# A change to a kernel

A Trainium2 kernel in raw Bass. Each change is traced through the code before it is run; then its result is given, and at the end why.

## The inputs

The reference program's inputs, by name, type and shape:

~~~text
dense_ctx: float32 [1024, 16]
ids: int32 [1024, 32]
tbl_0: float32 [1250, 64]
tbl_1: float32 [125000, 64]
tbl_2: float32 [12500, 64]
tbl_3: float32 [12500, 64]
tbl_4: float32 [1250, 64]
tbl_5: float32 [1000, 64]
tbl_6: float32 [1000, 64]
tbl_7: float32 [125000, 64]
tbl_8: float32 [1000, 64]
tbl_9: float32 [125000, 64]
tbl_10: float32 [12500, 64]
tbl_11: float32 [1250, 64]
tbl_12: float32 [1250, 64]
tbl_13: float32 [1250, 64]
tbl_14: float32 [1000, 64]
tbl_15: float32 [12500, 64]
tbl_16: float32 [1000, 64]
tbl_17: float32 [1250, 64]
tbl_18: float32 [1250, 64]
tbl_19: float32 [1250, 64]
tbl_20: float32 [1000, 64]
tbl_21: float32 [1250, 64]
tbl_22: float32 [1000, 64]
tbl_23: float32 [1000, 64]
tbl_24: float32 [12500, 64]
tbl_25: float32 [1000, 64]
tbl_26: float32 [1250, 64]
tbl_27: float32 [12500, 64]
tbl_28: float32 [1000, 64]
tbl_29: float32 [1250, 64]
tbl_30: float32 [1000, 64]
tbl_31: float32 [1000, 64]
W_top1: float32 [272, 512]
b_top1: float32 [512]
W_top2: float32 [512, 256]
b_top2: float32 [256]
W_top3: float32 [256, 1]
L0_rec_kernel: float32 [64, 496, 64]
L0_rec_W: float32 [256, 496]
L0_rec_b: float32 [256]
~~~

## The kernel

This version passes the check below.

~~~python
import itertools
import numpy as np
import concourse.bass as bass
from concourse import mybir
from contextlib import ExitStack
F32 = mybir.dt.float32
I32 = mybir.dt.int32
ALU = mybir.AluOpType
ACT = mybir.ActivationFunctionType
FIELDS, DIM, BATCH, DENSE = 32, 64, 1024, 16
P = 128
BLOCKS = FIELDS // 2
C_OUT, H1, H2 = 256, 512, 256
PASS_ROWS = (128, 256, 256, 256, 128)
NPASS = len(PASS_ROWS)
PASS_AT = [sum(PASS_ROWS[:p]) for p in range(NPASS)]
XT_AT = (0, 128, 384, 0, 256)
XT_AFTER = (None, None, None, 1, 1)
XT_ROWS = 640
HALF = 512
HALVES = BATCH // HALF
B_FIRST = 4
B_PLACES = (2, 6, 10, 13, 17, 20)
B_FIELDS = 4
def steps_of_a_pass():
    steps, b_steps = [], []
    def extra(kind, w):
        a = 8 * w
        e = a + 4
        even, odd = {
            "X": ((a + 2, (a, a + 1)), (e + 3, (e, e + 1))),
            "Y": ((e, (e + 2, e + 1)), (a + 1, (a, a + 3))),
            "Z": ((e + 2, (e + 1, e + 3)), (a + 3, (a, a + 2))),
        }[kind]
        return (kind, w, 4 * w + 3, even, odd)
    for n in range(1, BLOCKS):
        for m in range(n - n % 2):
            other = n >= B_FIRST and 2 * m < B_FIELDS
            (b_steps if other else steps).append(
                ("B" if other else "R", m, n, (2 * n, (2 * m, 2 * m + 1)), (2 * n + 1, (2 * m, 2 * m + 1))))
        if n % 8 == 7:
            steps += [extra("X", n // 4 - 1), extra("X", n // 4)]
        if n % 4 == 0:
            steps += [extra("Y", n // 4 - 1), extra("Z", n // 4 - 1)]
    steps += [extra("Y", 3), extra("Z", 3)]
    assert len(b_steps) == 4 * len(B_PLACES)
    out, quads = [], []
    for u in range(len(steps) // 4 + 1):
        for b, place in enumerate(B_PLACES):
            if place == u:
                out += b_steps[4 * b:4 * b + 4]
                quads += [len(steps) // 2 + 2 * b, len(steps) // 2 + 2 * b + 1]
        out += steps[4 * u:4 * u + 4]
        quads += [2 * u, 2 * u + 1][:len(steps[4 * u:4 * u + 4]) // 2]
    return out, quads
STEPS, QUADS = steps_of_a_pass()
NSTEPS = len(STEPS)
assert NSTEPS == FIELDS * (FIELDS - 1) // 8 and sorted(QUADS) == list(range(NSTEPS // 2))
MACROS = [(p, s, HALF // PASS_ROWS[p]) for p in range(NPASS) for s in range(0, NSTEPS, HALF // PASS_ROWS[p])]
NM = len(MACROS)
TBUFS = 3
PRODS = 8
QUARTERS = 4
Q_QUADS = 16
GROUP = 4
LAG = TBUFS
def is_b(i):
    return STEPS[MACROS[i][1]][0] == "B"
B_MACROS = [i for i in range(NM) if is_b(i)]
B_NUMBER = {i: b for b, i in enumerate(B_MACROS)}
SUM_MACROS = [i for i in range(NM) if not is_b(i)]
SUM_NUMBER = {i: n for n, i in enumerate(SUM_MACROS)}
BPRODS = 2
def quarter_of(i):
    p, s, _ = MACROS[i]
    return p, QUADS[s // 2] // Q_QUADS
def last_macro(p):
    return max(i for i in range(NM) if MACROS[i][0] == p)
def b_macros_until(p):
    return sum(1 for i in B_MACROS if MACROS[i][0] <= p)
def groups():
    out = []
    for key, members in itertools.groupby(SUM_MACROS, quarter_of):
        members = list(members)
        n = -(-len(members) // GROUP)
        cuts = [len(members) * k // n for k in range(n + 1)]
        out += [(key, members[a:b]) for a, b in zip(cuts, cuts[1:])]
        if key[1] == QUARTERS - 2 and quarter_of(SUM_MACROS[-1])[1] == key[1]:
            out.append(((key[0], QUARTERS - 1), []))
    return out
GROUP_QUARTERS, GROUPS = zip(*groups())
GROUP_OF = {i: g for g, members in enumerate(GROUPS) for i in members}
QUARTER_END = [g for g in range(len(GROUPS)) if GROUP_QUARTERS[g:g + 1] != GROUP_QUARTERS[g + 1:g + 2]]
SUMS_AT = [members[-1] + LAG if members else last_macro(p) + LAG + 1 for (p, _), members in zip(GROUP_QUARTERS, GROUPS)]
SUMS_BEHIND = {at: g for g, at in enumerate(SUMS_AT) if at < NM}
assert all(quarter_of(b) == (MACROS[b][0], QUARTERS - 1) for b in B_MACROS)
SUMS_LEFT = [g for g, at in enumerate(SUMS_AT) if at >= NM]
assert len(SUMS_BEHIND) + len(SUMS_LEFT) == len(GROUPS)
assert all(g in QUARTER_END for g in SUMS_LEFT) and len(SUMS_LEFT) <= 2
assert max(map(len, GROUPS)) + LAG <= PRODS
def pij_row(s, h, half):
    quad = QUADS[s // 2]
    return P * (quad // 16) + 32 * (2 * (s % 2) + h) + 2 * (quad % 16) + half
FREE_ROW, FREE_ROWS = 28, DENSE // 4
assert max(pij_row(s, 0, 1) for s in range(NSTEPS)) == P * (QUARTERS - 1) + 64 + FREE_ROW - 1
NB = NPASS * BLOCKS
GSLOTS = 7
B_BLOCKS = B_FIELDS // 2
def slot_of(b):
    p, n = b // BLOCKS, b % BLOCKS
    if n < B_BLOCKS:
        return GSLOTS + B_BLOCKS * (p % 2) + n
    return (p * (BLOCKS - B_BLOCKS) + n - B_BLOCKS) % GSLOTS
SLOT = [slot_of(b) for b in range(NB)]
BEFORE_IN_SLOT = [max((a for a in range(b) if SLOT[a] == SLOT[b]), default=None) for b in range(NB)]
def tiles_in(b):
    return PASS_ROWS[b // BLOCKS] // P
def landed(b):
    return sum(32 * tiles_in(i) for i in range(b + 1) if SLOT[i] == SLOT[b])
def needs(i):
    p, s, k = MACROS[i]
    return p * BLOCKS + max(STEPS[s + j][2] for j in range(k))
TURNED = BLOCKS
SINGLES = 8
EVENTS = [("w", 0), ("x", (0,)), ("w", 1), ("x", (1,)), ("x", (2,)), ("x", (3,)), ("x", (4,)), ("w", 2), ("x", (5,)),
          ("w", 3), ("x", (6,)), ("x", (7,))]
EVENTS += [("x", (b, b + 1)) for b in range(SINGLES, TURNED, 2)]
EVENT_OF = {b: e for e, (kind, bs) in enumerate(EVENTS) if kind == "x" for b in bs}
FOLDED = max(e for e, (kind, _) in enumerate(EVENTS) if kind != "x") + 1
YSLOTS = 4
def slot_count(b, each):
    return each * sum(1 for i in range(TURNED, b + 1) if i % YSLOTS == b % YSLOTS)
def event_places():
    lead, each, way = 5.5, 1.25, 6.5
    lands, at = [], lead
    for b in range(NB):
        at += 2 * tiles_in(b) * each
        lands.append(at)
    before, pre, post, e, pe, dve = {}, {}, {}, 0, 8.0, 8.0
    turns, turn, done, there = {}, TURNED, [], {}
    def due(e):
        return lands[EVENTS[e][1][-1]] if EVENTS[e][0] == "x" else 0
    for i in range(NM):
        ahead = needs(min(i + 6, NM - 1))
        while turn < NB and (turn <= ahead or (lands[turn] + 1 <= dve and not turns.get(i))):
            turns.setdefault(i, []).append(turn)
            dve = max(dve, lands[turn]) + 0.2 + 0.13 * tiles_in(turn)
            there[turn] = dve + way
            turn += 1
        while e < len(EVENTS) and e <= EVENT_OF.get(needs(i), -1):
            before.setdefault(i, []).append(e)
            pe = max(pe, due(e)) + 1.5
            e += 1
        pe = max([pe, there.get(needs(i), 0)] + done[-TBUFS:][:1] * (i >= TBUFS)) + 0.86
        dve = max(dve, pe + 0.2) + 1.14
        done.append(dve + 0.1)
        if i in SUMS_BEHIND:
            if e < len(EVENTS) and due(e) <= pe:
                pre.setdefault(i, []).append(e)
                pe += 0.6
                e += 1
            pe = max([pe] + [done[j] for j in GROUPS[SUMS_BEHIND[i]][-1:]]) + 0.43 * len(GROUPS[SUMS_BEHIND[i]]) + 0.28
            if e < len(EVENTS) and due(e) <= pe:
                post.setdefault(i, []).append(e)
                pe += 0.6
                e += 1
    assert e == len(EVENTS) and turn == NB
    return before, pre, post, turns
EVENTS_BEFORE, EVENTS_PRE, EVENTS_POST, TURNS_BEFORE = event_places()
PLACE = {EVENTS[e][1][-1]: i for i, es in EVENTS_BEFORE.items() for e in es if EVENTS[e][0] == "x"}
PLACE |= {EVENTS[e][1][-1]: i + 1 for at in (EVENTS_PRE, EVENTS_POST) for i, es in at.items() for e in es}
PLACE |= {b: i + 5 for i, bs in TURNS_BEFORE.items() for b in bs}
TURN_OF = {b: n for n, b in enumerate(range(TURNED, NB))}
MIX_USES = []
for p in range(NPASS):
    for w in range(4):
        uses = [i for i, (q, s, k) in enumerate(MACROS) if q == p
                and any(STEPS[s + j][0] in "YZ" and STEPS[s + j][1] == w for j in range(k))]
        MIX_USES.append((p, w, uses[0], uses[-1]))
MIX_AT = {}
for n, (p, w, first, _) in enumerate(MIX_USES):
    at = max(first - (4 if p else 1), PLACE[p * BLOCKS + 4 * w + 3], MIX_USES[n - 2][3] + 1 if n > 1 else 0)
    assert at <= first
    MIX_AT.setdefault(at, []).append(n)
B_RATE, B_LAG = 4, LAG
B_PARTS_AT, parts = {}, []
for i in range(NM):
    parts += [(i - B_LAG, part) for part in range(16 if i >= B_LAG and is_b(i - B_LAG) else 0)]
    B_PARTS_AT[i], parts = parts[:B_RATE], parts[B_RATE:]
B_PARTS_AT[NM - 1] += parts
assert not any(is_b(i) for i in range(NM - B_LAG, NM))
K_CHUNKS = [(0, 4), (4, 8)] + [(s, min(s + 12, NSTEPS)) for s in range(8, NSTEPS, 12)]
K_CHUNK_OF = {s: c for c, (a, b) in enumerate(K_CHUNKS) for s in range(a, b)}
K_HELD = {c: c - 2 for c in range(2, 2 + GSLOTS)}
WARM_UPS = {0: 6}
TOWER_LOADS = 3
def build(nc, dense_t, ids, tables, w_pair, b_pair, w1, w1t, b1, w2, b2, w3, kres_in, ident_in, sel_in, squares, out):
    ctx = ExitStack()
    with ctx:
        def sb(name, shape, dt=F32):
            return ctx.enter_context(nc.sbuf_tensor(name, shape, dt))
        def sem(name):
            return ctx.enter_context(nc.semaphore(name))
        xt = sb("xt", [P, BLOCKS, XT_ROWS])
        kres = sb("kres", [P, NSTEPS * P])
        prod = sb("prod", [P, PRODS, 2, 512])
        gathered = [sb(f"gathered{i}", [P, 2, P]) for i in range(GSLOTS)]
        xb = sb("xb", [P, 2, 2, B_BLOCKS, P])
        bprod = sb("bprod", [P, BPRODS, 2, 512])
        b_sums = sb("b_sums", [P, 2, 2, P])
        turned = sb("turned", [P, YSLOTS, 2, P])
        mixed = sb("mixed", [P, 2, 2, 2, max(PASS_ROWS)])
        pij = sb("pij", [P, QUARTERS, BATCH])
        w_eff = sb("w_eff", [P, QUARTERS, H1])
        w2_sb = sb("w2_sb", [P, 4, H2])
        w3_sb = sb("w3_sb", [P, 2])
        b2_sb = sb("b2_sb", [P, H2 // P])
        b_eff = sb("b_eff", [P, H1 // P])
        b1_sb = sb("b1_sb", [P, H1 // P])
        w1t_sb = sb("w1t_sb", [P, H1 // P, C_OUT])
        bp_sb = sb("bp_sb", [P, C_OUT])
        b_fold = sb("b_fold", [P, H1 // P])
        wide = sb("wide", [P, 3 * P])
        ident = wide[:, P:2 * P]
        sel = sb("sel", [P, 62])
        idx = sb("idx", [P, BATCH // P, FIELDS], I32)
        wp_sb = pij[:, 0:2, HALF:]
        w1_sb = pij[:, 2:4, HALF:]
        h1 = kres[:, 0:4 * BATCH].rearrange("p (c n) -> p c n", c=4)
        h2 = kres[:, 4 * BATCH:6 * BATCH].rearrange("p (c n) -> p c n", c=2)
        y_sb = kres[0:1, 6 * BATCH:7 * BATCH]
        t_ps = ctx.enter_context(nc.psum_tensor("t_ps", [P, TBUFS, 2, 512], F32))
        acc = ctx.enter_context(nc.psum_tensor("acc", [P, 512], F32))
        tp = ctx.enter_context(nc.psum_tensor("tp", [P, 512], F32))
        banks = [t_ps[:, (NM + i // 2) % TBUFS, i % 2, :] for i in range(2 * TBUFS)]
        def block_tile(b):
            if b % BLOCKS < B_BLOCKS:
                return xb[:, b // BLOCKS % 2, :, b % BLOCKS, :]
            return gathered[SLOT[b]][:]
        idx_in = sem("idx_in")
        ident_loaded = sem("ident_loaded")
        sel_in_sb = sem("sel_in_sb")
        idx_rest_in = sem("idx_rest_in")
        w_in = sem("w_in")
        bias_in = sem("bias_in")
        bias_steps = sem("bias_steps")
        k_in = [sem(f"k_in{c}") for c in range(len(K_CHUNKS))]
        block_in = [sem(f"block_in{i}") for i in range(GSLOTS + 2 * B_BLOCKS)]
        b_sums_clear = sem("b_sums_clear")
        b_summed = sem("b_summed")
        turned_ready = sem("turned_ready")
        out_moved = [sem(f"out_moved{i}") for i in range(YSLOTS)]
        moved = [sem(f"moved{i}") for i in range(YSLOTS)]
        tp_filled = sem("tp_filled")
        tp_stored = sem("tp_stored")
        mixed_ready = sem("mixed_ready")
        t_ready = sem("t_ready")
        prod_ready = sem("prod_ready")
        summed = sem("summed")
        pij_ready = sem("pij_ready")
        w_eff_in = sem("w_eff_in")
        dense_in = [sem(f"dense_in{p}") for p in range(NPASS)]
        tower_in = sem("tower_in")
        mm_done = sem("mm_done")
        act_done = sem("act_done")
        out_done = sem("out_done")
        block = ctx.enter_context(nc.Block())
        @block.sync
        def _(sp):
            def load_k(c):
                a, b = K_CHUNKS[c]
                sp.dma_start(kres[:, a * P:b * P], kres_in[:, a * P:b * P]).then_inc(k_in[c], 16)
            def free_rows(x, g):
                return x[32 * g + FREE_ROW:32 * g + 32, QUARTERS - 1, :]
            ids_at = ids.rearrange("(t p) f -> p t f", p=P)
            sp.dma_start(idx[:, 0, :], ids_at[:, 0, :]).then_inc(idx_in, 16)
            sp.dma_start(ident, ident_in).then_inc(ident_loaded, 16)
            load_k(0)
            load_k(1)
            sp.dma_start(idx[:, 1:, :], ids_at[:, 1:, :]).then_inc(idx_rest_in, 16)
            sp.dma_start(sel[:], sel_in).then_inc(sel_in_sb, 16)
            for c in range(2, len(K_CHUNKS)):
                if c in K_HELD:
                    sp.wait_ge(block_in[SLOT[K_HELD[c]]], landed(K_HELD[c]))
                load_k(c)
            for dst, src in ((w1t_sb[:], w1t.rearrange("p (m c) -> p m c", c=C_OUT)), (bp_sb[:], b_pair), (b1_sb[:], b1)):
                sp.dma_start(dst, src).then_inc(bias_in, 16)
            for dst, src in ((w2_sb[:], w2.rearrange("(c p) n -> p c n", p=P)), (w3_sb[:], w3), (b2_sb[:], b2)):
                sp.dma_start(dst, src).then_inc(tower_in, 16)
            sp.wait_ge(tp_stored, FOLDED)
            for g in range(4):
                row = C_OUT + FREE_ROWS * g
                sp.dma_start(free_rows(w_eff, g), w1[row:row + FREE_ROWS, :]).then_inc(w_eff_in, 16)
            def move_out(b):
                k = tiles_in(b)
                sp.wait_ge(turned_ready, TURN_OF[b] + 1)
                if b - YSLOTS >= TURNED:
                    sp.wait_ge(moved[b % YSLOTS], slot_count(b - YSLOTS, 16))
                for q in range(4):
                    sp.dma_start(squares[b % YSLOTS, :, :, 0:k, q, :].rearrange("k r t c -> r t k c"),
                                 turned[32 * q:32 * q + 32, b % YSLOTS, 0:k, :].rearrange("r t (k c) -> r t k c", k=4),
                                 ).then_inc(out_moved[b % YSLOTS], 16)
            def move_in(b):
                p, n = b // BLOCKS, b % BLOCKS
                if XT_AFTER[p] is not None and n == 0:
                    sp.wait_ge(prod_ready, last_macro(XT_AFTER[p]) + 1)
                sp.wait_ge(out_moved[b % YSLOTS], slot_count(b, 64))
                sp.dma_start(xt[:, n, XT_AT[p]:XT_AT[p] + PASS_ROWS[p]],
                             squares[b % YSLOTS, :, :, 0:tiles_in(b), :, :].rearrange("k r t q c -> (k r) (t q c)"),
                             ).then_inc(moved[b % YSLOTS], 16)
            def load_dense(p):
                sp.wait_ge(pij_ready, QUARTERS * (p + 1))
                rows = slice(PASS_AT[p], PASS_AT[p] + PASS_ROWS[p])
                for g in range(4):
                    sp.dma_start(free_rows(pij, g)[:, rows],
                                 dense_t[FREE_ROWS * g:FREE_ROWS * (g + 1), rows]).then_inc(dense_in[p], 16)
            for b in range(TURNED, NB):
                move_out(b)
                behind = int(tiles_in(b) == 1)
                if b - behind >= TURNED and tiles_in(b - behind) == tiles_in(b):
                    move_in(b - behind)
                if b % BLOCKS == 0 and b // BLOCKS >= 2:
                    load_dense(b // BLOCKS - 2)
            move_in(NB - 1)
            for p in range(NPASS - 2, NPASS):
                load_dense(p)
            sp.wait_ge(act_done, HALVES * (4 + 2 + 1))
            sp.dma_start(out, y_sb).then_inc(out_done, 16)
            sp.wait_ge(out_done, 16)
        @block.gpsimd
        def _(pool):
            pool.wait_ge(idx_in, 16)
            for b in range(NB):
                p, n = b // BLOCKS, b % BLOCKS
                if (p, n) == (1, 0):
                    pool.wait_ge(idx_rest_in, 16)
                a = BEFORE_IN_SLOT[b]
                if a is not None:
                    if a < TURNED:
                        pool.wait_ge(tp_filled, EVENT_OF[a] + 1)
                    else:
                        pool.wait_ge(turned_ready, TURN_OF[a] + 1)
                    if n < B_BLOCKS:
                        last = max(i for i in B_MACROS if MACROS[i][0] == a // BLOCKS)
                        pool.wait_ge(prod_ready, last + 1)
                for t in range(tiles_in(b)):
                    for half in range(2):
                        f = 2 * n + half
                        pool.indirect_dma_start(
                            out=block_tile(b)[:, t, DIM * half:DIM * (half + 1)], out_offset=None,
                            in_=tables[f],
                            in_offset=bass.IndirectOffsetOnAxis(ap=idx[:, PASS_AT[p] // P + t, f:f + 1], axis=0),
                        ).then_inc(block_in[SLOT[b]], 16)
        @block.tensor
        def _(pe):
            def event(e):
                kind, what = EVENTS[e]
                for _ in range(WARM_UPS.get(e, 0)):
                    pe.matmul(acc[:, 0:P], ident, ident, start=True, stop=True)
                if e:
                    pe.wait_ge(tp_stored, e)
                if kind == "x":
                    for n, b in enumerate(what):
                        pe.wait_ge(block_in[SLOT[b]], landed(b))
                        for t in range(tiles_in(b)):
                            at = (n * tiles_in(b) + t) * P
                            mm = pe.transpose(tp[:, at:at + P], block_tile(b)[:, t, :], ident)
                else:
                    if what == 0:
                        pe.wait_ge(w_in, 32)
                    for c in range(2):
                        mm = pe.matmul(tp[:], wp_sb[:, c, P * what:P * (what + 1)], w1_sb[:, c, :],
                                       start=(c == 0), stop=(c == 1))
                mm.then_inc(tp_filled, 1)
            seen = {"k": -1, "x": -1}
            def products(i):
                p, first, k = MACROS[i]
                rows = PASS_ROWS[p]
                while seen["k"] < K_CHUNK_OF[first + k - 1]:
                    seen["k"] += 1
                    pe.wait_ge(k_in[seen["k"]], 16)
                while seen["x"] < needs(i):
                    seen["x"] += 1
                    b = seen["x"]
                    if b >= TURNED:
                        pe.wait_ge(moved[b % YSLOTS], slot_count(b, 16))
                    elif b == min(needs(i), TURNED - 1):
                        pe.wait_ge(tp_stored, EVENT_OF[b] + 1)
                if i >= TBUFS:
                    pe.wait_ge(prod_ready, i - TBUFS + 1)
                for j in range(2 if is_b(i) else 0):
                    s, at = (first, P * j) if k == 2 else (first + 2 * j, 0)
                    for h in range(2):
                        mm = pe.matmul(t_ps[:, i % TBUFS, h, 256 * j:256 * (j + 1)],
                                       xt[64 * h:64 * h + 64, STEPS[s][2], XT_AT[p] + at:XT_AT[p] + at + P],
                                       kres[64 * h:64 * h + 64, s * P:(s + 2) * P], start=True, stop=True)
                for s in range(0 if is_b(i) else k):
                    for h in range(2):
                        centre = STEPS[first + s][3 + h][0]
                        mm = pe.matmul(t_ps[:, i % TBUFS, h, s * rows:(s + 1) * rows],
                                       kres[64 * h:64 * h + 64, (first + s) * P:(first + s + 1) * P],
                                       xt[64 * h:64 * h + 64, centre // 2, XT_AT[p]:XT_AT[p] + rows],
                                       start=True, stop=True)
                mm.then_inc(t_ready, 1)
            def sum_over_e(g):
                p, q = GROUP_QUARTERS[g]
                rows = PASS_ROWS[p]
                if g and GROUP_QUARTERS[g - 1] != (p, q):
                    pe.wait_ge(pij_ready, p * QUARTERS + q)
                if GROUPS[g]:
                    pe.wait_ge(prod_ready, GROUPS[g][-1] + 1)
                for i in GROUPS[g]:
                    _, first, k = MACROS[i]
                    for s in range(k):
                        c = QUADS[(first + s) // 2] % Q_QUADS
                        for h in range(2):
                            col = 2 * ((first + s) % 2) + h
                            mm = pe.matmul(acc[32 * col:32 * col + 32, 0:rows], sel[:, 30 - 2 * c:62 - 2 * c],
                                           prod[:, SUM_NUMBER[i] % PRODS, h, s * rows:(s + 1) * rows],
                                           start=(c == 0), stop=(c == Q_QUADS - 1))
                if g in QUARTER_END and q == QUARTERS - 1:
                    pe.wait_ge(b_summed, b_macros_until(p))
                    tiles = rows // P
                    for t in range(tiles):
                        for col in range(4):
                            mm = pe.matmul(acc[32 * col:32 * col + 32, 0:rows], b_sums[:, p % 2, t, 32 * col:32 * col + 32],
                                           wide[:, P * (1 - t):P * (1 - t) + rows],
                                           start=(t == 0 and not GROUPS[g]), stop=(t == tiles - 1))
                mm.then_inc(summed, 1)
            pe.wait_ge(ident_loaded, 16)
            for i in range(NM):
                for e in EVENTS_BEFORE.get(i, ()):
                    event(e)
                products(i)
                for e in EVENTS_PRE.get(i, ()):
                    event(e)
                if i in SUMS_BEHIND:
                    if SUMS_BEHIND[i] == 0:
                        pe.wait_ge(sel_in_sb, 16)
                    sum_over_e(SUMS_BEHIND[i])
                for e in EVENTS_POST.get(i, ()):
                    event(e)
            count = [0]
            def layer_bank(terms):
                n = count[0]
                count[0] += 1
                if n >= len(banks):
                    pe.wait_ge(act_done, n - len(banks) + 1)
                for k, (w, x) in enumerate(terms):
                    mm = pe.matmul(banks[n % len(banks)], w, x, start=(k == 0), stop=(k == len(terms) - 1))
                mm.then_inc(mm_done, 1)
            def first_layer(half, m):
                layer_bank([(w_eff[:, c, P * m:P * (m + 1)], pij[:, c, half * HALF:(half + 1) * HALF])
                            for c in range(QUARTERS)])
            pe.wait_ge(tower_in, 16 * TOWER_LOADS)
            pe.wait_ge(w_eff_in, 16 * 4)
            for p in range(NPASS - 2):
                pe.wait_ge(dense_in[p], 16 * 4)
            pe.wait_ge(prod_ready, NM - 2)
            for m in range(2):
                first_layer(0, m)
                for g in SUMS_LEFT[m:m + 1]:
                    sum_over_e(g)
            for m in range(2, 4):
                first_layer(0, m)
            for p in range(NPASS - 2, NPASS):
                pe.wait_ge(dense_in[p], 16 * 4)
            for m in range(4):
                first_layer(1, m)
            for half in range(HALVES):
                pe.wait_ge(act_done, 4 * half + 4)
                for m in range(2):
                    layer_bank([(w2_sb[:, c, P * m:P * (m + 1)], h1[:, c, half * HALF:(half + 1) * HALF])
                                for c in range(4)])
            for c in range(2):
                pe.wait_ge(act_done, HALVES * (4 + 2) - 1 + c)
                for half in range(HALVES):
                    mm = pe.matmul(banks[half][32 * half:32 * half + 1, :], w3_sb[:, c:c + 1],
                                   h2[:, c, half * HALF:(half + 1) * HALF], start=(c == 0), stop=(c == 1))
            mm.then_inc(mm_done, 1)
        @block.vector
        def _(dve):
            def factors(i, s, k):
                p, first, _ = MACROS[i]
                kind, m, _, _, _ = STEPS[first + s]
                if kind == "B":
                    if PASS_ROWS[p] == P:
                        return xb[:, p % 2, 0].rearrange("p n c -> p (n c)").unsqueeze(1).to_broadcast([P, 4, 256])
                    return xb[:, p % 2].rearrange("p t n c -> p (t n c)").unsqueeze(1).to_broadcast([P, 2, 512])
                rows = slice(XT_AT[p], XT_AT[p] + PASS_ROWS[p])
                if kind == "R":
                    return xt[:, m:m + k, rows].unsqueeze(1).to_broadcast([P, 2, k, PASS_ROWS[p]])
                if kind == "X":
                    return xt[:, 4 * m:4 * m + 8, rows].rearrange("p (s h o) n -> p h s o n", s=2, h=2)[:, :, :, 0, :]
                return mixed[:, (4 * p + m) % 2, :, :, 0:PASS_ROWS[p]]
            def multiply(i):
                p, first, k = MACROS[i]
                if is_b(i):
                    if i == min(b for b in B_MACROS if MACROS[b][0] == p):
                        for b in range(p * BLOCKS, p * BLOCKS + B_BLOCKS):
                            dve.wait_ge(block_in[SLOT[b]], landed(b))
                    dve.wait_ge(t_ready, i + 1)
                    n = B_NUMBER[i]
                    if n >= BPRODS:
                        dve.wait_ge(b_summed, n - BPRODS + 1)
                    to, t = (x.rearrange("p h (j c) -> p (h j) c", j=k // 2)
                             for x in (bprod[:, n % BPRODS, :, :], t_ps[:, i % TBUFS, :, :]))
                    nc.vector.tensor_tensor(to, t, factors(i, 0, k), ALU.mult).then_inc(prod_ready, 1)
                    return
                for n, use in enumerate(MIX_USES):
                    if use[2] == i:
                        dve.wait_ge(mixed_ready, n + 1)
                dve.wait_ge(t_ready, i + 1)
                n = SUM_NUMBER[i]
                if n >= PRODS:
                    dve.wait_ge(summed, GROUP_OF[SUM_MACROS[n - PRODS]] + 1)
                to, t = (x.rearrange("p h (s n) -> p h s n", s=k)
                         for x in (prod[:, n % PRODS, :, :], t_ps[:, i % TBUFS, :, :]))
                row = [STEPS[first + s][:3] for s in range(k)]
                whole = all(r == ("R", row[0][1] + s, row[0][2]) for s, r in enumerate(row))
                at = k if whole else 2
                for s in range(0, k, at):
                    last = nc.vector.tensor_tensor(to[:, :, s:s + at, :], t[:, :, s:s + at, :], factors(i, s, at),
                                                   ALU.mult)
                last.then_inc(prod_ready, 1)
            def fold_bias():
                dve.wait_ge(bias_in, 48)
                nc.vector.tensor_tensor(w1t_sb[:], w1t_sb[:], bp_sb[:].unsqueeze(1).to_broadcast([P, H1 // P, C_OUT]),
                                        ALU.mult).then_inc(bias_steps, 1)
                dve.wait_ge(bias_steps, 1)
                nc.vector.tensor_reduce(b_fold[:], w1t_sb[:], mybir.AxisListType.X, ALU.add).then_inc(bias_steps, 1)
                dve.wait_ge(bias_steps, 2)
                nc.vector.tensor_tensor(b_eff[:], b_fold[:], b1_sb[:], ALU.add).then_inc(bias_steps, 1)
            def turn(b):
                dve.wait_ge(block_in[SLOT[b]], landed(b))
                if b - YSLOTS >= TURNED:
                    dve.wait_ge(out_moved[b % YSLOTS], slot_count(b - YSLOTS, 64))
                k = tiles_in(b)
                if b % BLOCKS < B_BLOCKS:
                    for t in range(k):
                        last = nc.vector.transpose(turned[:, b % YSLOTS, t, :], block_tile(b)[:, t, :])
                else:
                    last = nc.vector.transpose(turned[:, b % YSLOTS, 0:k, :].rearrange("p t n -> p (t n)"),
                                               block_tile(b)[:, 0:k, :].rearrange("p t n -> p (t n)"))
                last.then_inc(turned_ready, 1)
            for x in (wide[:, 0:P], wide[:, 2 * P:], b_sums[:]):
                nc.vector.memset(x, 0.0).then_inc(b_sums_clear, 1)
            for i in range(NM):
                for b in TURNS_BEFORE.get(i, ()):
                    turn(b)
                multiply(i)
            fold_bias()
        @block.scalar
        def _(act):
            act.dma_start(wp_sb, w_pair.rearrange("(c p) n -> p c n", p=P)).then_inc(w_in, 16)
            act.dma_start(w1_sb, w1[0:C_OUT, :].rearrange("(c p) n -> p c n", p=P)).then_inc(w_in, 16)
            def copy(dst, src):
                return nc.scalar.activation(dst, src, ACT.Copy)
            def store(e):
                kind, what = EVENTS[e]
                act.wait_ge(tp_filled, e + 1)
                if kind == "x":
                    p, n, k = what[0] // BLOCKS, what[0] % BLOCKS, len(what)
                    last = copy(xt[:, n:n + k, XT_AT[p]:XT_AT[p] + PASS_ROWS[p]],
                                tp[:, 0:k * PASS_ROWS[p]].rearrange("p (k n) -> p k n", k=k))
                else:
                    last = copy(w_eff[:, what, :], tp[:])
                last.then_inc(tp_stored, 1)
            def mix(n):
                p, w, _, _ = MIX_USES[n]
                if n > 1:
                    act.wait_ge(prod_ready, MIX_USES[n - 2][3] + 1)
                for b in range(p * BLOCKS + 4 * w, p * BLOCKS + 4 * w + 4):
                    if b >= TURNED:
                        act.wait_ge(moved[b % YSLOTS], slot_count(b, 16))
                if b < TURNED:
                    act.wait_ge(tp_stored, EVENT_OF[b] + 1)
                rows = slice(XT_AT[p], XT_AT[p] + PASS_ROWS[p])
                a, c, e, g = (xt[:, 4 * w + i, rows] for i in range(4))
                to = mixed[:, n % 2, :, :, 0:PASS_ROWS[p]]
                lo, hi = slice(0, DIM), slice(DIM, P)
                copy(to[lo, 0, 0], g[lo])
                copy(to[hi, 0, 0], e[hi])
                copy(to[lo, 0, 1], e[hi])
                copy(to[hi, 0, 1], g[hi])
                copy(to[lo, 1], a[lo].unsqueeze(1).to_broadcast([DIM, 2, PASS_ROWS[p]]))
                copy(to[hi, 1, 0], c[hi])
                copy(to[hi, 1, 1], c[lo]).then_inc(mixed_ready, 1)
            def store_pij(g):
                p, q = GROUP_QUARTERS[g]
                act.wait_ge(summed, g + 1)
                copy(pij[:, q, PASS_AT[p]:PASS_AT[p] + PASS_ROWS[p]], acc[:, 0:PASS_ROWS[p]]).then_inc(pij_ready, 1)
            def sum_b(i, part):
                p, first, k = MACROS[i]
                n = B_NUMBER[i]
                h, j, m, half = part // 8, part // 4 % 2, part // 2 % 2, part % 2
                s, t = (first + m, j) if k == 2 else (first + 2 * j + m, 0)
                row = pij_row(s, h, half) % P
                if n == 0 and part == 0:
                    act.wait_ge(b_sums_clear, 3)
                if part == 0:
                    act.wait_ge(prod_ready, i + 1)
                x = bprod[:, n % BPRODS, h, 256 * j + 128 * m + 64 * half:256 * j + 128 * m + 64 * half + 64]
                last = nc.scalar.activation(x, x, ACT.Copy, accum_out=b_sums[:, p % 2, t, row:row + 1])
                if part == 15:
                    last.then_inc(b_summed, 1)
            for i in range(NM):
                for e in EVENTS_BEFORE.get(i, ()):
                    store(e)
                for m in MIX_AT.get(i, ()):
                    mix(m)
                for e in EVENTS_PRE.get(i, ()):
                    store(e)
                if i in SUMS_BEHIND and SUMS_BEHIND[i] in QUARTER_END:
                    store_pij(SUMS_BEHIND[i])
                for e in EVENTS_POST.get(i, ()):
                    store(e)
                for b, part in B_PARTS_AT.get(i, ()):
                    sum_b(b, part)
            count = [0]
            def finish(dst, bias):
                n = count[0]
                count[0] += 1
                act.wait_ge(mm_done, n + 1)
                nc.scalar.activation(dst, banks[n % len(banks)], ACT.Relu, bias=bias).then_inc(act_done, 1)
            act.wait_ge(bias_steps, 3)
            act.wait_ge(tower_in, 16 * TOWER_LOADS)
            for half in range(HALVES):
                for m in range(4):
                    finish(h1[:, m, half * HALF:(half + 1) * HALF], b_eff[:, m:m + 1])
                    for g in SUMS_LEFT[m:m + 1] if half == 0 else ():
                        store_pij(g)
            for half in range(HALVES):
                for m in range(2):
                    finish(h2[:, m, half * HALF:(half + 1) * HALF], b2_sb[:, m:m + 1])
            act.wait_ge(mm_done, HALVES * (4 + 2) + 1)
            for half in range(HALVES):
                copy(y_sb[:, half * HALF:(half + 1) * HALF],
                     banks[half][32 * half:32 * half + 1, :]).then_inc(act_done, 1)
def lay_out(inputs):
    a = {k: np.asarray(v) for k, v in inputs.items()}
    rows, cols = np.triu_indices(FIELDS, k=1)
    number = {(int(i), int(j)): p for p, (i, j) in enumerate(zip(rows, cols))}
    k_in, w_in = a["L0_rec_kernel"], a["L0_rec_W"]
    kres = np.zeros((2, DIM, NSTEPS, 2, DIM), k_in.dtype)
    w_pair = np.zeros((C_OUT, QUARTERS * P), w_in.dtype)
    for s, step in enumerate(STEPS):
        for h in range(2):
            centre, leaves = step[3 + h]
            for half, leaf in enumerate(leaves):
                n = number[min(leaf, centre), max(leaf, centre)]
                k_pair = k_in[:, n, :]
                kres[h, :, s, half, :] = k_pair if leaf < centre else k_pair.T
                w_pair[:, pij_row(s, h, half)] = w_in[:, n]
    sel = np.zeros((P, 62), np.float32)
    sel[0:64, 30] = 1.0
    sel[64:128, 31] = 1.0
    def columns(x):
        return np.ascontiguousarray(x.reshape(-1, P).T)
    return {
        "dense_t": np.ascontiguousarray(a["dense_ctx"].T), "ids": a["ids"],
        **{f"tbl_{f}": a[f"tbl_{f}"] for f in range(FIELDS)},
        "w_pair": w_pair, "b_pair": np.broadcast_to(a["L0_rec_b"].reshape(1, -1), (P, C_OUT)),
        "w1": a["W_top1"],
        "w1t": a["W_top1"][:C_OUT].T.reshape(H1 // P, P, C_OUT).transpose(1, 0, 2).reshape(P, -1), "b1": columns(a["b_top1"]), "w2": a["W_top2"], "b2": columns(a["b_top2"]),
        "w3": columns(a["W_top3"]), "kres": kres.reshape(P, NSTEPS * P),
        "ident": np.eye(P, dtype=np.float32), "sel": sel,
    }
def kernel(**inputs):
    import concourse.bacc as bacc
    from concourse.bass_utils import run_bass_kernel_spmd
    arrays = {f"{k}_dram": np.ascontiguousarray(v) for k, v in lay_out(inputs).items()}
    nc = bacc.Bacc("TRN2", target_bir_lowering=False, num_devices=1)
    d = {k[:-5]: nc.dram_tensor(k, v.shape, mybir.dt.from_np(v.dtype), kind="ExternalInput").ap()
         for k, v in arrays.items()}
    out = nc.dram_tensor("y_dram", (1, BATCH), F32, kind="ExternalOutput").ap()
    squares = nc.dram_tensor("squares_dram", (YSLOTS, 4, 32, 2, 4, 32), F32, kind="Internal").ap()
    build(nc, d["dense_t"], d["ids"], [d[f"tbl_{f}"] for f in range(FIELDS)], d["w_pair"], d["b_pair"], d["w1"],
          d["w1t"], d["b1"], d["w2"], d["b2"], d["w3"], d["kres"], d["ident"], d["sel"], squares, out)
    r = run_bass_kernel_spmd(nc, [arrays], core_ids=[0])
    return np.asarray(r.results[0]["y_dram"]).reshape(BATCH, 1)
~~~

## The check

Each version is built for the chip and then run in the instruction-level simulator with its race detector on. The run must end, and the outputs must be finite and agree with the reference within bounds. A version can fail by a data race, a semaphore race, a deadlock, NaN or inf, wrong values, a read of memory that it has not written, or a refusal by the build. The simulator fills memory that was never written with NaN and refuses most reads of bytes that still belong to an earlier tile. The race detector takes semaphore waits and drains, with what follows from them, as order. Queue order serves between TensorE's matmuls and transposes, except in the row-tile case below; on another engine it does not order a compute instruction's write after an earlier compute instruction's read, whatever the distance. It also counts as data races, when nothing orders them, two engines on one PSUM bank and 32-partition quadrant, reads included; two matmuls from different row tiles of one tiling mode into one bank and quadrant; and two Pool instructions in which different Q7 cores both read or both write the same 16 partitions, the cores being counted from each operand's start partition. A wait on an engine's compute instruction covers its earlier compute instructions. Most reads of SBUF or PSUM bytes last written under another tensor's name are refused, padding included.

## Change 1, to the kernel above

~~~diff
--- before.py
+++ after.py
@@ -11,12 +11,12 @@
 P = 128
 BLOCKS = FIELDS // 2
 C_OUT, H1, H2 = 256, 512, 256
-PASS_ROWS = (128, 256, 256, 256, 128)
+PASS_ROWS = (128, 128, 256, 256, 256)
 NPASS = len(PASS_ROWS)
 PASS_AT = [sum(PASS_ROWS[:p]) for p in range(NPASS)]
-XT_AT = (0, 128, 384, 0, 256)
-XT_AFTER = (None, None, None, 1, 1)
-XT_ROWS = 640
+XT_AT = (0, 128, 256, 0, 256)
+XT_AFTER = (None, None, None, 1, 2)
+XT_ROWS = 512
 HALF = 512
 HALVES = BATCH // HALF
 B_FIRST = 4
@@ -141,7 +141,7 @@
     def due(e):
         return lands[EVENTS[e][1][-1]] if EVENTS[e][0] == "x" else 0
     for i in range(NM):
-        ahead = needs(min(i + 6, NM - 1))
+        ahead = needs(min(i + TBUFS, NM - 1))
         while turn < NB and (turn <= ahead or (lands[turn] + 1 <= dve and not turns.get(i))):
             turns.setdefault(i, []).append(turn)
             dve = max(dve, lands[turn]) + 0.2 + 0.13 * tiles_in(turn)
@@ -179,7 +179,7 @@
         MIX_USES.append((p, w, uses[0], uses[-1]))
 MIX_AT = {}
 for n, (p, w, first, _) in enumerate(MIX_USES):
-    at = max(first - (4 if p else 1), PLACE[p * BLOCKS + 4 * w + 3], MIX_USES[n - 2][3] + 1 if n > 1 else 0)
+    at = max(first - (4 if p else 1), min(first, PLACE[p * BLOCKS + 4 * w + 3]), MIX_USES[n - 2][3] + 1 if n > 1 else 0, max(MIX_AT, default=0))
     assert at <= first
     MIX_AT.setdefault(at, []).append(n)
 B_RATE, B_LAG = 4, LAG
@@ -316,12 +316,15 @@
                                  dense_t[FREE_ROWS * g:FREE_ROWS * (g + 1), rows]).then_inc(dense_in[p], 16)
             for b in range(TURNED, NB):
                 move_out(b)
-                behind = int(tiles_in(b) == 1)
-                if b - behind >= TURNED and tiles_in(b - behind) == tiles_in(b):
-                    move_in(b - behind)
+                if tiles_in(b) > 1:
+                    move_in(b)
+                else:
+                    if b > TURNED and tiles_in(b - 1) == 1:
+                        move_in(b - 1)
+                    if b == NB - 1 or tiles_in(b + 1) > 1:
+                        move_in(b)
                 if b % BLOCKS == 0 and b // BLOCKS >= 2:
                     load_dense(b // BLOCKS - 2)
-            move_in(NB - 1)
             for p in range(NPASS - 2, NPASS):
                 load_dense(p)
             sp.wait_ge(act_done, HALVES * (4 + 2 + 1))
~~~

### Trace

1. The hunks in order.
 - Constants: `PASS_ROWS` becomes (128,128,256,256,256). `PASS_AT` becomes 0,128,256,512,768. `XT_AT`, `XT_AFTER` and `XT_ROWS` (640 to 512) move the xt windows.
 - `ahead` looks `TBUFS` = 3 macros forward instead of 6, which moves the DVE turns.
 - `MIX_AT` clips PLACE to `first` and becomes monotone, which moves the ACT mixes.
 - The SP loop has a new `move_in` order: at once for two-tile blocks, one block late for one-tile blocks. This touches `moved`, `out_moved` and xt.

2. Macro counts. NSTEPS = 124, and k = 4,4,2,2,2 gives 31+31+62+62+62 = 248 = NM, as before. Passes cover macros 0-30, 31-61, 62-123, 124-185 and 186-247. `banks` therefore keeps its rotation.

3. xt windows. Pass 0 has 0:128, pass 1 128:256, pass 2 256:512, pass 3 0:256 and pass 4 256:512, all inside 512 rows.
 - Does pass 3 overwrite rows still read? `sp.wait_ge(prod_ready, last_macro(XT_AFTER[p]) + 1)` waits for 62, meaning all of passes 0 and 1. DVE reads are covered directly, PE reads through `t_ready`, and ACT's mix reads through `mixed_ready`.
 - Pass 4 waits for 124, all of pass 2. The wait stands at n = 0, and later blocks follow in the same SP stream. Closed.

4. `move_in` by hand. b=16 issues `move_out` only, and b=17 adds `move_in(16)`. b=31 gives `move_in(30)` and then, as `tiles_in(32)` is 2, `move_in(31)`. b=32 moves out and in, and b=79 likewise; `b == NB - 1` is not reached because that block has two tiles. Every block moves once. `move_out(b)` waits for `moved` of b-4, and `move_in(b)` for all 64 of `out_moved`, so the increments of two blocks of one slot never overlap. PE's count `slot_count(b, 16)` is exact.

5. Can the late move deadlock pass 1? Block b reaches xt only after `turned_ready` for b+1, so turn(b+1) must stand on DVE no later than the first multiply needing b. The needs within a k=4 pass, macro by macro, are 3,4,5,6,7,7,8,7,8,9,10,10,9,11,11,12,11,12,12,13,13,13,13,14,14,15,14,15,15,15,15. The condition is that some macro up to i+3 needs more than macro i.
 - Macro 0 needs 3, and macro 3 needs 6: met. Macro 6 needs 8, and macro 9 needs 9: met.
 - Macro 15 needs 12, and macros up to 18 need at most 12: not met by `ahead`. Macro 19 needs 13, and macros up to 22 need 13: not met. A lookahead of 6 did cover both.

6. The two gaps then rest on the other arm: `lands[turn] + 1 <= dve and not turns.get(i)`. Landings in pass 1 are 45.5 + 2.5(n+1): b=27 at 75.5, 28 at 78, 29 at 80.5, 30 at 83, 31 at 85.5.
 - The gap at macro 15 is i = 46 and requires turn(29) at or before 46. Macro 41 needs block 26, so pe there is at least 73 + 0.33 + 6.5 = 79.8, and dve after it is at least about 82. Turn(28) can thus be placed by 42, and turn(29), due at 81.5, by 43 or soon after. Macro 44 needs block 27, giving dve at least 75.5 + 6.83 + 0.86 + 0.2 + 1.14 = 84.5, so 29 is placed by 45 in any case.
 - The gap at macro 19 is i = 50 and requires turn(30), due at 84. It goes in by 46. Block 31 moves without a successor.
 The eager arm fills both gaps, and the placement is fixed in program order at build, so run timing cannot reopen them.

7. Can eager turns block SP or DVE? turn(53) needs `out_moved` of 49, issued after `move_in(48)`, which waits for macro 61; block 53 lands near 195, long after pass 1. turn(69) needs `move_out(65)`, behind `move_in(64)`, which waits for macro 123. Block 69 lands near 275, while pass 2 ends near 180. `load_dense(0)`, (1) and (2), behind blocks 32, 48 and 64, wait for `pij_ready` 4, 8 and 12, produced about three macros after passes 0, 1 and 2. Those turns are placed near times 91, 171 and 251, later than that. No cycle.

8. Pool. xb of pass p waits for the last B macro of pass p-2. Blocks 32, 48 and 64 are turned well after it. Gathered slots wait for `tp_filled` or an earlier turn on DVE. `landed` sums 32 times the tiles per slot, so mixed tile counts remain exact.

9. Mixes. Does the clip make ACT block for a turn behind itself? Take w=0 of pass 1: first = 32, block 19, which needs turn(20) by macro 29 (`ahead` there is 20). ACT waits at 32, after all that DVE needs to reach 29. For w=1, turn(24) stands near 34 and first is 39. In two-tile passes turns stand at least 3 macros before `first`, and `at` is no lower than min(first, j+5). Each Y/Z pair is one macro, so the reuse term and `max(MIX_AT, default=0)` stay below `first`; the assertion holds.

10. Sums at the end. With k=2, quarter 3 of the last pass has macros 246 and 247 (quads 48, 49), at 250. Quarter 2 ends at 245, at 248. Both are left, both are quarter ends, and the count is 2. `prod_ready` NM-2 covers macro 245, whose PSUM slot is 248 % 3 = 2, the slot of banks 0 and 1. Banks 2-5 follow the second sum's wait for NM.

11. First layer. Half 0 reads pij columns 0:512, exactly passes 0-2, whose `dense_in` is awaited. Half 1 waits for passes 3 and 4. The weights held in pij columns 512 and above are overwritten only by pass 3's store, later than before and long after FOLDED.

12. B products. Pass 1 uses the k=4 form with xb parity 1, tile 0, and `wide[:, P:2P]` as one identity. Pass 3 writes `b_sums` parity 1 long after ACT's `store_pij` of pass 1 waited on `summed`. Pass 4 likewise follows pass 2.

13. Weighing: xt shrinks, and no new operand form appears. The riskiest change is the one-block-late move in pass 1 with the shorter lookahead. It is closed by `lands[turn] + 1 <= dve`, which puts turns 29 and 30 ahead of macros 46 and 50. The forecast is a pass, with a deadlock the main residual risk.

Verdict before the run: it passes the check (chance of passing: 83 in 100).

### Result

The version passed the check. It also gave the right result on a Trainium2 chip.

## Why change 1 passed

A near version failed with a data race:

~~~text
RaceCondition: Single-core race (core 0)
READ(mixed) without proper synchronization with prior op WRITE(mixed) which is Activation instruction #133, but this READ is only synchronized with Activation instructions through #128.
Prior Instruction I-5403 : ACT Activation wait:S[tp_stored]>=16 out=[dt.float32@mixed_set+1024:[[2048, 64], [1, 128]]] in=[dt.float32@xt_set+7680:[[8192, 64], [1, 128]], 0, 1, 0] func=ActivationFunctionType.Copy 
[cut]
~~~

From that version to this one:

~~~diff
--- before.py
+++ after.py
@@ -180,5 +180,5 @@
 MIX_AT = {}
 for n, (p, w, first, _) in enumerate(MIX_USES):
-    at = max(first - (4 if p else 1), min(first, PLACE[p * BLOCKS + 4 * w + 3]), MIX_USES[n - 2][3] + 1 if n > 1 else 0)
+    at = max(first - (4 if p else 1), min(first, PLACE[p * BLOCKS + 4 * w + 3]), MIX_USES[n - 2][3] + 1 if n > 1 else 0, max(MIX_AT, default=0))
     assert at <= first
     MIX_AT.setdefault(at, []).append(n)
@@ -317,10 +317,13 @@
             for b in range(TURNED, NB):
                 move_out(b)
-                behind = int(tiles_in(b) == 1)
-                if b - behind >= TURNED and tiles_in(b - behind) == tiles_in(b):
-                    move_in(b - behind)
+                if tiles_in(b) > 1:
+                    move_in(b)
+                else:
+                    if b > TURNED and tiles_in(b - 1) == 1:
+                        move_in(b - 1)
+                    if b == NB - 1 or tiles_in(b + 1) > 1:
+                        move_in(b)
                 if b % BLOCKS == 0 and b // BLOCKS >= 2:
                     load_dense(b // BLOCKS - 2)
-            move_in(NB - 1)
             for p in range(NPASS - 2, NPASS):
                 load_dense(p)
~~~

The place that could most easily break is the order of mixes on ACT. DVE waits `mixed_ready, n + 1`, a count that identifies a mix only if mixes are issued in number order; that rule is in the code.

Pass 1 now has k = 4, so mix 4 is first used at macro 32 and its floor is 32 - 4 = 28. Mix 3, of pass 0, is first used at 30 and its floor is 29. Without `max(MIX_AT, default=0)`, mix 4 can therefore be placed at 28, ahead of mix 3, provided `PLACE[19]` is at most 28. Its increment is then the fourth, and the read of mix 3's data passes too early.

The message fits. `mixed_set+1024` is the odd buffer, `xt_set+7680` is block 15 (15 × 512) and `tp_stored` 16 is block 15's event, so the write is mix 3's first copy. The reader's instruction is cut; it is likely macro 30's multiply, synchronized only through mix 4's last copy.

With the new term mix 4 cannot precede 29, where it is appended behind mix 3. In the kernel before the change pass 1 had k = 2: mix 4's first use was 34 and its floor 30, above 29.

The trace in hindsight. The trace settled the verdict on the late moves (steps 5 and 6), and its needs list and two gaps recount correctly. It missed what the near version shows: that `mixed_ready` needs the mixes in number order.

Step 9 quotes `max(MIX_AT, default=0)` but checks it only against `first`. Its "ACT waits at 32" is false on the message's evidence: mix 4 came before mix 3 in the near version, so it stood at 28, and here it stands at 29.

Step 7's "pass 2 ends near 180" is an estimate. Step 11's "overwritten only by pass 3's store" is too narrow: pass 4's store and the dense loads of both passes write those columns too, later still. The pass settles, for the simulator and the one chip run, the deadlock doubts of steps 5 to 9.

To carry over. When a change moves numbered producers that share one counting semaphore, check that their issue order still matches the numbers the waits assume, especially across a pass boundary whose step size changed.
